# A change to a kernel

A Trainium2 kernel in raw Bass. Each change is traced through the code before it is run; then its result is given, and at the end why.

## The inputs

The reference program's inputs, by name, type and shape:

~~~text
L0_attn_a_x: float32 [2, 1024, 256]
L0_attn_a_Wq: float32 [256, 256]
L0_attn_a_Wk: float32 [256, 64]
L0_attn_a_Wv: float32 [256, 64]
L0_attn_a_Wo: float32 [256, 256]
L0_attn_a_b_out: float32 [256]
L0_attn_b_W_in: float32 [768, 256]
L0_attn_b_b_in: float32 [768]
L0_attn_b_W_out: float32 [256, 256]
L0_attn_b_b_out: float32 [256]
L0_ffn_Wr: float32 [256, 4]
L0_ffn_br: float32 [4]
L0_ffn_Wg: float32 [4, 256, 1024]
L0_ffn_Wu: float32 [4, 256, 1024]
L0_ffn_Wd: float32 [4, 1024, 256]
L1_attn_a_Wq: float32 [256, 256]
L1_attn_a_bq: float32 [256]
L1_attn_a_Wk: float32 [256, 256]
L1_attn_a_bk: float32 [256]
L1_attn_a_Wv: float32 [256, 256]
L1_attn_a_bv: float32 [256]
L1_attn_a_Wo: float32 [256, 256]
L1_attn_a_bo: float32 [256]
L1_attn_b_Wq: float32 [256, 256]
L1_attn_b_bq: float32 [256]
L1_attn_b_Wk: float32 [64, 256]
L1_attn_b_bk: float32 [64]
L1_attn_b_Wv: float32 [64, 256]
L1_attn_b_bv: float32 [64]
L1_attn_b_Wo: float32 [256, 256]
L1_attn_b_bo: float32 [256]
L1_ffn_gate_w: float32 [256, 8]
L1_ffn_w_gate: float32 [8, 256, 176]
L1_ffn_w_up: float32 [8, 256, 176]
L1_ffn_w_down: float32 [8, 176, 256]
L1_ffn_sw_gate: float32 [256, 352]
L1_ffn_sw_up: float32 [256, 352]
L1_ffn_sw_down: float32 [352, 256]
~~~

## The kernel

This version passes the check below. Parts that the changes do not touch are left out, as marked.

~~~python
from contextlib import ExitStack
import concourse.bass as bass
from concourse import mybir
ALU = mybir.AluOpType
ACT = mybir.ActivationFunctionType
AX_X = mybir.AxisListType.X
F32 = mybir.dt.float32
BF16 = mybir.dt.bfloat16
U32 = mybir.dt.uint32
P = 128
D = 256
FT = D // P
NB, SEQ = 2, 1024
NTOK = NB * SEQ
NT = NTOK // P
BT = SEQ // P
NG = NT // 4
LN_EPS = 1e-5
L1_TILES = 2 * NT + 8 - 1
RING = 3
# ... lines 21 to 28 stand in the diff
GROUPS = [(0,), (1,), (2, 3), (4,), (5,), (6,), (7,), (8,), (9,), (10, 11)]
MAX_STEPS = [(0, i, h) for i in range(4) for h in (0, 2)] + [(1, i, h) for i in range(4, 8) for h in range(GQ)]
SLOTS = 3
ST_BANK, ACC_BANK, TURN_BANK = 4, 6, 7
# ... lines 33 to 37 left out
class Core:
    def __init__(self, nc, ctx):
        self.nc, self.ctx, self.shared, self.counted = nc, ctx, {}, {}
        self.x = self.sb("x_res", [P, NT, D], F32)
        self.yn = self.sb("y_norm", [P, NT, D], F32)
        self.yt = self.sb("y_t", [P, FT, NTOK], F32)
        self.cx_pad = self.sb("ctx", [P, NT * D + D], F32)
        self.cx = self.cx_pad[:, 0:NT * D]
        self.stats = self.sb("ln_stats", [P, NT, 6], F32)
        self.mv = self.sb("ln_mv", [P, NT, 2], F32)
        self.rstd = self.sb("ln_rstd", [P, NT], F32)
        self.vareps = self.sb("ln_vareps", [P, NT], F32)
        self.mhalf = self.sb("minus_half", [P, NT], F32)
        self.half = self.sb("plus_half", [P, NT], F32)
        self.identf = self.sb("identf", [P, P], F32)
        self.identb = self.sb("identb", [P, P], BF16)
        self.region = {"w": self.sb("region_w", [P, 24576], F32), "a": self.sb("region_a", [P, 11450], F32)}
        self.psum = ctx.enter_context(nc.psum_tensor("psum", [P, 8, 512], F32))
        self.bank = [self.psum[:, i, :] for i in range(8)]
        self.sorted = nc.dram_tensor("sorted_rows", [L1_TILES * P, D], F32, kind="Internal").ap()
        self.results = nc.dram_tensor("result_rows", [L1_TILES * P, D], F32, kind="Internal").ap()
        self.zeros_out = self.sem("zeros_out")
    def sb(self, name, shape, dt):
        return self.ctx.enter_context(self.nc.sbuf_tensor(name, shape, dt))
    def sem(self, name):
        return self.ctx.enter_context(self.nc.semaphore(name))
# ... lines 64 to 67 left out
class Carve:
    def __init__(self, region, at=0):
        self.region, self.at = region, at
    def take(self, free, dt=F32, parts=P):
        n = 1
        for f in free:
            n *= f
        words = n if dt == F32 else (n + 1) // 2
        v = self.region[0:parts, self.at:self.at + words]
        self.at += words
        assert self.at <= self.region.shape[1], self.at
        if dt != F32:
            v = v.bitcast(dt)
        if len(free) == 2:
            v = v.rearrange("p (a b) -> p a b", a=free[0])
        if len(free) == 3:
            v = v.rearrange("p (a b c) -> p a b c", a=free[0], b=free[1])
        return v
# ... lines 86 to 88 left out
class Counted:
    def __init__(self, sem, base):
        self.sem, self.base = sem, base
    def at(self, n):
        return n + self.base if self.base else n
class Stage:
    def count(self, c, kind, **totals):
        counted = []
        for name, total in totals.items():
            key = f"{kind}_{name}"
            sem, base = c.counted.get(key) or (c.sem(key), 0)
            counted.append(Counted(sem, base))
            c.counted[key] = (sem, base + total)
        return counted
# ... lines 103 to 109 left out
class Start(Stage):
    def __init__(self, c, x, identf, identb):
        self.c, self.x_dram, self.identf, self.identb = c, x, identf, identb
        self.x_in = [c.sem(f"x_in{g}") for g in range(NG)]
        self.const_in = c.sem("const_in")
        self.consts = c.sem("consts_set")
        self.zeros = c.cx_pad[:, NT * D:NT * D + D]
    def sync(self, sp):
# ... lines 118 to 122 left out
        sp.dma_start(c.identb[:, :], self.identb).then_inc(self.const_in, 16)
# ... lines 124 to 138 left out
class LayerNorm(Stage):
    def __init__(self, c, k, before):
        self.c, self.k, self.before = c, k, before
        self.stat = c.shared_sem("ln_stat")
        self.aggr = c.shared_sem("ln_aggr")
        self.veps = c.shared_sem("ln_veps")
        self.rstd = c.shared_sem("ln_rstd")
        self.norm = c.shared_sem("ln_norm")
        self.turned = c.shared_sem("ln_turned")
        self.yt0 = c.shared_sem("ln_yt0")
        self.yt1 = c.shared_sem("ln_yt1")
# ... lines 150 to 154 left out
    def vector(self, dve):
# ... lines 156 to 162 left out
        def normalize(g):
            dve.wait_ge(self.rstd, NG * k + g + 1)
            for t in range(4 * g, 4 * g + 4):
                dve.tensor_scalar(c.yn[:, t, :], c.x[:, t, :], c.mv[:, t, 0:1], c.rstd[:, t:t + 1],
                                  ALU.subtract, ALU.mult).then_inc(self.norm, 1)
        def copies(g):
# ... lines 169 to 208 left out
class Project(Stage):
    def __init__(self, c, k, source, w, before):
        self.c, self.k, self.source, self.w, self.before = c, k, source, w, before
        self.turned = c.shared_sem("project_turned")
        self.ot0 = c.shared_sem("project_ot0")
        self.ot1 = c.shared_sem("project_ot1")
        self.prod = c.shared_sem("project_prod")
        self.added = c.shared_sem("project_added")
    def tensor(self, pe):
# ... lines 218 to 227 left out
        def multiply(g):
            pe.wait_ge(self.ot0, NG * k + g + 1)
            pe.wait_ge(self.ot1, NG * k + g + 1)
            for q in range(4):
# ... lines 232 to 237 left out
                mm.then_inc(self.prod, 1)
# ... lines 239 to 255 left out
    def finish_vector(self, dve, g):
# ... lines 257 to 259 left out
        for t in range(4 * g, 4 * g + 4):
            dve.wait_ge(self.prod, NT * k + t + 1)
            dve.tensor_tensor(c.x[:, t, :], c.bank[t % 4][:, 0:D], c.x[:, t, :], ALU.add).then_inc(self.added, 1)
        dve.wait_ge(self.added, NT * k + 4 * g + 4)
    def region_free(self, sp):
        sp.wait_ge(self.added, NT * (self.k + 1))
# ... lines 266 to 281 stand in the diff
        r = Carve(c.region["a"])
        self.wo = r.take([FT, D])
# ... lines 284 to 293 stand in the diff
        self.rden = r.take([4, GQ])
        yn, yt = Carve(c.yn.rearrange("p t d -> p (t d)")), Carve(c.yt[:, 0, :])
        self.qp_words = [at.take([GQ * SEQ // 2]) for at in (yn, yn, yt)]
        self.qp = [words.bitcast(BF16).rearrange("p (h t) -> p h t", h=GQ) for words in self.qp_words]
        both = r.at
        self.w = r.take([FT, 3 * P])
        self.cos = r.take([BT, hd])
        self.sin = r.take([BT, hd])
        self.bias = r.take([3 * P])
        cx = Carve(c.cx)
        self.rot = [cx.take([QK_COLS]) for _ in range(2)]
        self.rotb = [cx.take([QK_COLS]) for _ in range(2)]
        self.qk = [cx.take([QK_COLS]) for _ in range(4)]
        self.rest = [cx.take([512]) for _ in range(2)]
        self.parts = [r.take([3, 512], BF16) for _ in range(3)]
        r = Carve(c.region["a"], both)
# ... lines 310 to 324 stand in the diff
        self.m_in = [self.m_in0, self.m_in1]
    def all_parts_out(self, eng):
        for s in self.parts_out:
# ... lines 328 to 331 left out
    def every_unit(self, eng, unit, ahead=1):
        unit(0, 0, left=self.units - 1)
        rounds = (self.units - 1 - ahead) // SLOTS
        with eng.Fori(0, rounds) as k:
            for i in range(1, SLOTS + 1):
# ... lines 337 to 343 left out
    def turned_out(self, u, half):
        if half == 0:
            return u * 4 + 3
        return u * 4 + (4 if isinstance(u, int) and u == self.units - 1 else 6)
    def sync(self, sp):
        d, hd = self.dram, self.hd
        for dst, src in ((self.w, d["w"].rearrange("(f p) n -> p f n", p=P)),
                         (self.cos, d["tables"][0].rearrange("(t p) n -> p t n", p=P)),
                         (self.sin, d["tables"][1].rearrange("(t p) n -> p t n", p=P)),
                         (self.bias, d["bias"].partition_broadcast(P))):
            sp.dma_start(dst, src).then_inc(self.w_in.sem, 16)
        for dst, src in ((self.wo, d["wo"].rearrange("(f p) n -> p f n", p=P)),
# ... lines 356 to 374 stand in the diff
            b, at = divmod(512 * g, SEQ)
            rows = P if f < FT else QK_COLS - D
            if f < FT:
                dst = self.q_dram[:, b * D + P * f:b * D + P * f + P, at:at + 512]
            else:
                dst = self.k_dram[:, b * rows:b * rows + rows, at:at + 512]
            sp.wait_ge(self.part1.sem, self.part1.at(n + 1))
            sp.wait_ge(self.part2.sem, self.part2.at(n + 1))
            sp.wait_ge(self.part3.sem, self.part3.at(n + 1))
            sp.dma_start(dst.rearrange("a f t -> f a t"), self.parts[n % 3][0:rows, :, :])\
# ... lines 385 to 403 stand in the diff
                self.side_loads.pop(0)(sp)
        self.every_unit(sp, unit, ahead=2)
        if self.late_loads:
            sp.wait_ge(self.pv.sem, self.pv.at(self.units * len(COLS)))
        for late in self.late_loads:
            late(sp)
    def gpsimd(self, pool):
        c, hd = self.c, self.hd
# ... lines 412 to 428 stand in the diff
        v_flat = self.v.rearrange("p u b d -> p (u b d)")
        def copy_v(u, slot):
# ... lines 431 to 441 stand in the diff
                    pool.wait_ge(self.exp.sem, self.exp.at(u * len(STEPS) + (s + 1)))
                    pool.nop(nofuse=True)
# ... lines 444 to 452 stand in the diff
        heads = QK_COLS // hd
        by_head = lambda z: z.rearrange("p (n d) -> p n d", d=hd)
        dve.wait_ge(self.w_in.sem, self.w_in.at(64))
        if hd != 8:
            dve.tensor_tensor(self.cos, self.cos, self.sin, ALU.add).then_inc(self.rotm.sem, 1)
        def rotate(t):
# ... lines 459 to 465 left out
            dve.wait_ge(self.prod.sem, self.prod.at(t + 1))
# ... lines 467 to 470 left out
            if hd == 8:
                h = hd // 2
                dve.tensor_tensor(aa, z, cos, ALU.mult).then_inc(self.rotm.sem, 1)
                dve.tensor_tensor(bb[:, :, 0:h], z[:, :, h:hd], over(self.sin[:, bt, 0:h], 1, heads),
                                  ALU.mult).then_inc(self.rotm.sem, 1)
                dve.tensor_tensor(bb[:, :, h:hd], z[:, :, 0:h], over(self.sin[:, bt, h:hd], 1, heads),
                                  ALU.mult).then_inc(self.rotm.sem, 1)
                dve.tensor_copy(v, zv).then_inc(self.v_done.sem, 1)
                dve.wait_ge(self.rotm.sem, self.rotm.at(3 * t + 3))
                dve.tensor_tensor(out, aa, bb, ALU.add).then_inc(self.qk_done.sem, 1)
            else:
                dve.tensor_tensor(aa, z, by_head(self.bias[:, 0:QK_COLS]), ALU.add).then_inc(self.rotm.sem, 1)
                dve.tensor_tensor(v, zv, by_head(self.bias[:, QK_COLS:3 * P]), ALU.add).then_inc(self.v_done.sem, 1)
                dve.wait_ge(self.rotm.sem, self.rotm.at(t + 2))
                dve.tensor_tensor(out, aa, cos, ALU.mult).then_inc(self.qk_done.sem, 1)
# ... lines 486 to 488 left out
        def cut_first(n):
            z, parts, rest = of(n)
# ... lines 491 to 493 left out
            dve.tensor_tensor(rest, z, parts[:, 0, :], ALU.subtract).then_inc(self.rest_done.sem, 1)
        def cut_second(n):
            z, parts, rest = of(n)
            dve.wait_ge(self.part2.sem, self.part2.at(n + 1))
            dve.tensor_tensor(parts[:, 2, :], rest, parts[:, 1, :], ALU.subtract).then_inc(self.part3.sem, 1)
# ... lines 499 to 508 left out
        def maxima(u, k0, k1):
            for k in range(k0, k1):
                half, i, h = MAX_STEPS[k]
# ... lines 512 to 536 stand in the diff
                dve.wait_ge(self.m_in[half].sem, self.m_in[half].at(u * 16))
            dve.tensor_copy(self.mrows[half][0:3 * GQ, :],
                            c.bank[TURN_BANK][0:3 * GQ, 0:256].bitcast(BF16)).then_inc(self.m_chain.sem, 1)
        def normalize(u, half):
            z = c.bank[TURN_BANK].rearrange("p (i h e) -> p i h e", i=4, e=32)
            at = u * (GQ * hd) + (u // self.nkv) * (BT * D - D) + 4 * half * D
            dst = c.cx_pad[:, bass.ds(at, 4 * D)].rearrange("p (i n) -> p i n", i=4)[:, :, 0:GQ * hd]
            dve.wait_ge(self.tb.sem, self.tb.at(self.turned_out(u, half)))
            dve.reciprocal(self.rden, z[:, :, :, hd]).then_inc(self.den.sem, 1)
            dve.wait_ge(self.den.sem, self.den.at(u * 2 + half + 1))
            dve.tensor_tensor(dst.rearrange("p i (h d) -> p i h d", d=hd), z[:, :, :, 0:hd],
                              over(self.rden, 3, hd), ALU.mult).then_inc(self.drained.sem, 1)
        def unit(u, slot, left):
# ... lines 550 to 556 stand in the diff
            if left:
                maxima(u + 1, 2, 4)
# ... lines 559 to 575 stand in the diff
        dve.wait_ge(self.biased.sem, self.biased.at(NT))
    def scalar(self, act):
        c = self.c
        def first(n):
# ... lines 580 to 597 left out
        def acc_out(u, half):
            act.wait_ge(self.pv.sem, self.pv.at(u * len(COLS) + (len(COLS) if half else 4)))
# ... lines 600 to 602 left out
        def unit(u, slot, left):
            first = isinstance(u, int) and u == 0
            for s, (i, j, col) in enumerate(STEPS):
                act.wait_ge(self.st.sem, self.st.at(u * len(STEPS) + s + 1))
                if not (first and col < P_RING):
                    act.wait_ge(self.pv.sem, self.pv.at(u * len(COLS) + (col + 1 - P_RING)))
# ... lines 609 to 617 left out
    def tensor(self, pe):
        c, hd = self.c, self.hd
        pe.wait_ge(self.w_in.sem, self.w_in.at(64))
# ... lines 621 to 632 left out
        for g in range(NG):
            self.ln.ready(pe, g)
            for t in range(4 * g, 4 * g + 4):
                if t >= 4:
                    pe.wait_ge(self.rotm.sem, self.rotm.at(3 * (t - 3) if hd == 8 else t - 2))
# ... lines 638 to 640 left out
                                   start=(f == 0), stop=(f == FT - 1))
                mm.then_inc(self.prod.sem, 1)
            if g:
                turn(g - 1)
# ... lines 645 to 674 stand in the diff
                pe.wait_ge(self.drained.sem, self.drained.at(u * 2 - 1))
            for i in range(4):
                mm = pe.transpose(c.bank[TURN_BANK].bitcast(BF16)[:, P * i:P * i + P], self.mparts[half][:, i, :],
                                  c.identb[:, :])
            mm.then_inc(self.tb.sem, 1)
        def turn_out(u, half):
            pe.wait_ge(self.acc_out.sem, self.acc_out.at(u * 2 + half + 1))
            if half and not (isinstance(u, int) and u == self.units - 1):
                pe.wait_ge(self.m_chain.sem, self.m_chain.at(u * 2 + 4))
            elif half:
                pe.wait_ge(self.drained.sem, self.drained.at(u * 2 + 1))
            elif isinstance(u, int) and u == 0:
                pe.wait_ge(self.m_chain.sem, self.m_chain.at(2))
# ... lines 688 to 693 left out
        def scores(u, s, slot, first):
            i, j, col = STEPS[s]
            if s == 0 or s == 10:
                rows_in = self.m_in[0 if s == 0 else 1]
                pe.wait_ge(rows_in.sem, rows_in.at((u + 1) * 16))
# ... lines 699 to 706 stand in the diff
            for col in group:
                half, j = COLS[col]
                if col == 0:
                    pe.wait_ge(self.vp_in.sem, self.vp_in.at(u + 1))
                if col == 4 or (col == 0 and not first):
# ... lines 712 to 715 left out
                lo = max(j - 4 * half, 0)
                for h in range(GQ):
                    mm = pe.matmul(c.bank[ACC_BANK][32 * h:32 * h + 32, P * lo:512], self.vp[slot][:, j, :],
                                   self.p[col % P_RING][:, h, lo:4, :], start=(j == 0), stop=(j == 4 * half + 3))
                mm.then_inc(self.pv.sem, 1)
        def maxima_at(s, first, left):
            if first:
                steps = [(0, k) for k in range(12, len(MAX_STEPS))] + [(1, k) for k in range(len(MAX_STEPS))]
                lo, hi = (2 * i if i < 8 else 16 + -(-(i - 8) * 5 // 7) for i in (s, s + 1))
                return steps[lo:hi]
            if not left or s not in MAX_AT or MAX_AT.index(s) >= len(MAX_STEPS):
                return []
            return [(1, MAX_AT.index(s))]
        def unit(u, slot, left):
# ... lines 730 to 745 stand in the diff
                    elif not first:
                        values(u - 1, VALUES_AT[s], (slot - 1) % SLOTS, False)
        for k in range(8):
            max_scores(0, k, 0)
        pe.wait_ge(self.rest_done.sem, self.rest_done.at(3 * NG))
        turn_max(0, 0)
        for k in range(8, 12):
            max_scores(0, k, 0)
        self.every_unit(pe, unit)
        values(self.units - 1, GROUPS[-1], (self.units - 1) % SLOTS, False)
        turn_out(self.units - 1, 1)
    def source(self, t, f):
        return self.c.cx[:, D * t + P * f:D * t + P * f + P]
    def finished(self, pe, g):
        if g == 0:
            pe.wait_ge(self.drained.sem, self.drained.at(2 * self.units))
class Routing(Stage):
    def __init__(self, c, kind, ln, experts, top, w, bias, const, carve, **more):
        self.c, self.ln, self.e, self.top, self.dram_w, self.dram_b = c, ln, experts, top, w, bias
# ... lines 765 to 775 left out
        self.z, self.pr, self.left, self.eq, self.place = t(), t(), t(), t(), t()
# ... lines 777 to 800 left out
    def sync(self, sp):
        sp.dma_start(self.w, self.dram_w.rearrange("(f p) e -> p f e", p=P)).then_inc(self.w_in.sem, 16)
        if self.dram_b is not None:
            sp.dma_start(self.b, self.dram_b.partition_broadcast(P)).then_inc(self.w_in.sem, 16)
        q = self.const
        for dst, src in ((self.lower, q["lower"]), (self.ones, q["ones"]),
                         (self.edges, q["edges"].partition_broadcast(P)),
                         (self.numbers, q["numbers"][0:self.tiles].partition_broadcast(P))):
            sp.dma_start(dst, src).then_inc(self.const_in.sem, 16)
    def w_loaded(self, eng):
        eng.wait_ge(self.w_in.sem, self.w_in.at(32 if self.dram_b is not None else 16))
# ... lines 812 to 814 left out
    def tensor(self, pe):
# ... lines 816 to 822 left out
        mm.then_inc(self.prod.sem, 1)
# ... lines 824 to 826 left out
        mm.then_inc(self.prod.sem, 1)
    def scalar(self, act):
        act.wait_ge(self.prod.sem, self.prod.at(1))
# ... lines 830 to 836 left out
    def choose(self, dve):
# ... lines 838 to 842 left out
        dve.wait_ge(self.prod.sem, self.prod.at(2))
# ... lines 844 to 849 left out
        dve.tensor_tensor(self.z, self.z, wide(self.s), ALU.subtract).then_inc(self.shifted.sem, 1)
# ... lines 851 to 855 left out
        left = self.pr
        for k in range(self.top):
# ... lines 858 to 863 left out
            if k + 1 < self.top:
# ... lines 865 to 867 left out
                left = self.left
# ... lines 869 to 872 left out
    def count_before(self, pe):
        e, before = self.e, self.c.bank[3]
        pe.wait_ge(self.const_in.sem, self.const_in.at(64))
        pe.wait_ge(self.hits.sem, self.hits.at(1))
        pe.matmul(before[:, 0:NT * e], self.lower, self.hitb.rearrange("p t e -> p (t e)"), start=True, stop=False,
                  skip_group_check=True)
        pe.matmul(before[:, NT * e:NT * e + e], self.ones, self.hitb[:, NT - 1, :], start=False, stop=False,
                  skip_group_check=True)
# ... lines 881 to 887 left out
        before = self.c.bank[3][:, 0:e * (NT + 1)].rearrange("p (t e) -> p t e", e=e)
# ... lines 889 to 926 left out
    def finish_vector(self, dve, g):
        c = self.c
        dve.wait_ge(self.gathered[g].sem, self.gathered[g].at(64 * self.top))
        for k, done in enumerate(self.added):
            for t in range(4 * g, 4 * g + 4):
                dve.scalar_tensor_tensor(out=c.x[:, t, :], in0=self.back[k][:, t, :], scalar=self.weight[k][:, t:t + 1],
                                         in1=c.x[:, t, :], op0=ALU.mult, op1=ALU.add).then_inc(done.sem, 1)
            dve.wait_ge(done.sem, done.at(4 * g + 4))
    def done(self, eng, g):
# ... lines 936 to 938 left out
class Routed(Routing):
    def __init__(self, c, ln, experts, weights, w, bias, const, carve):
        tiles = NT + experts - 1
        super().__init__(
            c, "routed", ln, experts, 1, w, bias, const, carve, y_in=16 * tiles, y_turned=tiles, y_set=tiles,
            gprod=2 * tiles, uprod=2 * tiles, silu=2 * tiles, h_done=2 * tiles, h_turned=2 * tiles, ht0=tiles,
            ht1=tiles, down=tiles, o_set=tiles, o_out=16 * tiles, gathered0=64, gathered1=64, gathered2=64,
            gathered3=64, added=NT)
        (self.y_in, self.y_turned, self.y_set, self.gprod, self.uprod, self.silu, self.h_done, self.h_turned,
         self.ht0, self.ht1, self.down, self.o_set, self.o_out, *gathered, added) = self.more
        self.gathered, self.added, self.back = gathered, [added], [c.yn]
        self.weights, self.hidden = weights, weights.hidden // experts
        self.wg, self.wu = weights.wg, weights.wu
        self.wd = weights.wd.rearrange("p j d -> p (j d)")
        assert self.hidden == 1024
        r = carve
        self.y = r.take([D])
        self.yt = r.take([FT, P])
        self.g = r.take([self.hidden])
        self.h = r.take([self.hidden])
        self.ht = r.take([self.hidden // P, P])
        self.o = r.take([D])
# ... lines 961 to 965 left out
    def sync(self, sp):
# ... lines 967 to 969 left out
        def load(k):
            sp.dma_start(self.y, c.sorted[bass.ds(k * P, P), :]).then_inc(self.y_in.sem, 16)
        def store(k):
            sp.wait_ge(self.o_set.sem, self.o_set.at(k + 1))
            sp.dma_start(c.results[bass.ds(k * P, P), :], self.o).then_inc(self.o_out.sem, 16)
# ... lines 975 to 1087 left out
class TopTwo(Routing):
    def __init__(self, c, ln, experts, weights, w, const, carve):
# ... lines 1090 to 1106 left out
        take = lambda free: [r.take(free) for _ in range(RING)]
# ... lines 1108 to 1152 left out
        for slot in self.o_out:
            eng.wait_ge(slot.sem, slot.at(16 * (self.tiles // RING)))
    def shared_steps(self, groups, up, down):
        m = self.weights.shared_tiles
        lo, hi = groups[0] * m, groups[-1] * m + m
# ... lines 1158 to 1162 left out
    def tensor(self, pe):
# ... lines 1164 to 1178 left out
        def shared_down(n):
# ... lines 1180 to 1184 left out
            for q in range(4):
                mm = pe.matmul(c.bank[4 + q // 2][:, D * (q % 2):D * (q % 2) + D], self.sh[n % 3][0:m, P * q:P * q + P],
                               w.sd[0:m, j, :], start=(j == 0 and q % 2 == 0), stop=(j == w.shared_tiles - 1),
                               skip_group_check=True)
# ... lines 1189 to 1307 left out
class KeyedSum(Stage):
    def __init__(self, c, name, ln, w, bias, cos, sin, wo, bias_out):
        self.c, self.ln = c, ln
        self.dram = (w, bias, cos, sin, wo, bias_out)
        r = Carve(c.region["a"])
        self.w = r.take([FT, 3 * D])
        self.bias = r.take([3 * D])
        self.cos = r.take([BT, P])
        self.sin = r.take([BT, P])
        self.wo = r.take([FT, D])
        self.bias_out = r.take([D])
        self.k = r.take([NT, D])
        self.ta = [r.take([2, P]) for _ in range(2)]
        self.tb = [r.take([2, P]) for _ in range(2)]
        self.ws = [r.take([FT, D]) for _ in range(NB)]
        self.ones = r.take([1])
        self.ss = r.take([NT])
        self.norm = r.take([NT])
        self.rnorm = r.take([NT])
        (self.w_in, self.prod, self.lin, self.v_done, self.cosm, self.sinm, self.rot, self.square, self.root,
         self.floor, self.rec, self.kv, self.sums, self.scaled, self.xy, self.biased, self.one) = (
            c.sem(f"{name}_{n}") for n in
            "w_in prod lin v_done cosm sinm rot square root floor rec kv sums scaled xy biased one".split())
    def sync(self, sp):
        w, bias, cos, sin, wo, bias_out = self.dram
        for dst, src in ((self.w, w.rearrange("(f p) n -> p f n", p=P)), (self.bias, bias.partition_broadcast(P)),
                         (self.cos, cos.rearrange("(t p) n -> p t n", p=P)),
                         (self.sin, sin.rearrange("(t p) n -> p t n", p=P)),
                         (self.wo, wo.rearrange("(f p) n -> p f n", p=P)),
                         (self.bias_out, bias_out.partition_broadcast(P))):
# ... lines 1338 to 1446 left out
class LinearAttention(Stage):
    HEAD = 16
    EPS = 1e-6
    def __init__(self, c, name, ln, wq, wkv, bq, bkv, wo, bo, decay, block, member, at):
        self.c, self.ln = c, ln
        self.dram = (wq, wkv, bq, bkv, wo, bo, decay, block, member)
        r = Carve(c.region["a"])
        self.wq = r.take([FT, D])
        self.wkv = r.take([FT, 2 * D])
        self.wo = r.take([FT, D])
        self.bq = r.take([FT])
        self.bkv = r.take([2 * D])
        self.bo = r.take([D])
        self.decay = r.take([BT])
        self.block = r.take([P])
        self.member = r.take([P // self.HEAD])
        self.kt = [r.take([D]) for _ in range(2)]
        self.nh = P // self.HEAD
        self.bd = [r.take([FT, P + self.nh]) for _ in range(NB)]
        self.den = [r.take([FT, self.nh]) for _ in range(2)]
        self.rden = [r.take([FT, self.nh]) for _ in range(2)]
        self.k = r.take([NT, D])
        r = Carve(c.region["w"], at)
        self.v = r.take([NT, FT, P + 1])
        self.qt = r.take([FT, NTOK])
        (self.w_in, self.qprod, self.q_done, self.kvprod, self.k_lin, self.v_done, self.k_done, self.one,
         self.sums, self.bd_done, self.outp, self.dn, self.rc, self.rd, self.o_done, self.biased) = (
            c.sem(f"{name}_{n}") for n in
            "w_in qprod q_done kvprod k_lin v_done k_done one sums bd_done outp dn rc rd o_done biased".split())
    def sync(self, sp):
        wq, wkv, bq, bkv, wo, bo, decay, block, member = self.dram
        for dst, src in ((self.wq, wq.rearrange("(f p) n -> p f n", p=P)),
# ... lines 1479 to 1482 left out
            sp.dma_start(dst, src).then_inc(self.w_in, 16)
    W_IN = 9 * 16
    def gpsimd(self, pool):
        c = self.c
        pool.wait_ge(self.w_in, self.W_IN)
# ... lines 1488 to 1491 left out
    def tensor(self, pe):
        c, nh = self.c, self.nh
        pe.wait_ge(self.w_in, self.W_IN)
# ... lines 1495 to 1529 left out
    def scalar(self, act):
        c = self.c
        act.wait_ge(self.w_in, self.W_IN)
        for g in range(NG):
            for o in range(FT):
                act.wait_ge(self.qprod, FT * g + o + 1)
                act.activation(self.qt[:, o, 512 * g:512 * g + 512], c.bank[o][:, :], ACT.Relu,
                               bias=self.bq[:, o:o + 1]).then_inc(self.q_done, 1)
    def vector(self, dve):
        c, nh = self.c, self.nh
        dve.wait_ge(self.w_in, self.W_IN)
        halves = lambda z: z.rearrange("p (f e) -> p f e", f=FT)
        for t in range(NT):
# ... lines 1543 to 1550 left out
            dve.tensor_scalar(self.k[:, t, :], self.kt[t % 2], 0.0, self.decay[:, t % BT:t % BT + 1], ALU.max,
                              ALU.mult).then_inc(self.k_done, 1)
        for b in range(NB):
            dve.wait_ge(self.sums, b + 1)
            for f in range(FT):
                z = c.bank[4 + b][:, D * f:D * f + P + 1]
                dve.tensor_tensor(self.bd[b][:, f, 0:P], z[:, 0:P], self.block, ALU.mult).then_inc(self.bd_done, 1)
                dve.tensor_scalar(self.bd[b][:, f, P:P + nh], self.member, z[:, P:P + 1], None,
                                  ALU.mult).then_inc(self.bd_done, 1)
        for t in range(NT):
# ... lines 1561 to 1564 left out
            dve.tensor_scalar(den, z[:, :, P:P + nh], decay, self.EPS, ALU.mult, ALU.add).then_inc(self.dn, 1)
# ... lines 1566 to 1568 left out
            dve.tensor_scalar(den, rden, decay, None, ALU.mult).then_inc(self.rd, 1)
            dve.wait_ge(self.rd, t + 1)
            dve.tensor_tensor(c.cx[:, D * t:D * t + D].rearrange("p (f h e) -> p f h e", f=FT, h=nh),
                              z[:, :, 0:P].rearrange("p f (h e) -> p f h e", h=nh), over(den, 3, self.HEAD),
                              ALU.mult).then_inc(self.o_done, 1)
# ... lines 1574 to 1578 left out
class Weights(Stage):
    def __init__(self, c, name, wg, wu, wd, hidden):
        self.c, self.hidden, self.dram = c, hidden, (wg, wu, wd)
        r = Carve(c.region["w"])
        self.nj = hidden // P
        self.wg, self.wu, self.wd = r.take([FT, hidden]), r.take([FT, hidden]), r.take([self.nj, D])
        self.end = r.at
        self.loaded = c.sem(name + "_loaded")
# ... lines 1587 to 1589 left out
    def loads(self):
        wg, wu, wd = self.dram
        return [lambda sp, dst=dst, src=src: sp.dma_start(dst, src).then_inc(self.loaded, 16)
# ... lines 1593 to 1597 left out
class SharedWeights(Stage):
    def __init__(self, c, name, wgu, wd, sg, su, sd):
        self.ln = None
        self.c, self.dram = c, (wgu, wd, sg, su, sd)
        self.experts, self.hidden, self.shared = wd.shape[0], wd.shape[1], sd.shape[0]
        self.shared_tiles = -(-self.shared // P)
        r = Carve(c.region["w"])
        self.wgu = r.take([FT, self.experts * 2 * self.hidden])
        self.wd0, self.wd1 = r.take([self.experts * D]), r.take([self.experts * D])
        self.sg, self.su, self.sd = r.take([FT, self.shared]), r.take([FT, self.shared]), r.take([self.shared_tiles, D])
        self.end = r.at
        self.loaded = c.sem(name + "_loaded")
        self.padded = c.sem(name + "_padded")
# ... lines 1611 to 1615 left out
    def sync(self, sp):
# ... lines 1617 to 1620 left out
        rest = self.hidden - P
        by_expert = lambda v: v.rearrange("p (e d) -> p e d", d=D)
        for dst, src in ((self.sg, sg.rearrange("(f p) n -> p f n", p=P)), (self.su, su.rearrange("(f p) n -> p f n", p=P)),
# ... lines 1624 to 1630 left out
            sp.dma_start(dst, src).then_inc(self.loaded, 16)
    def wait(self, eng):
        eng.wait_ge(self.loaded, 16 * 7)
class After(Stage):
    def __init__(self, stage):
        self.stage = stage
    def sync(self, sp):
        self.stage.region_free(sp)
class Finish(Stage):
    def __init__(self, c, out, before):
        self.c, self.out, self.before, self.out_done = c, out, before, c.sem("out_done")
# ... lines 1642 to 1653 left out
def build(nc, t, out):
    with ExitStack() as ctx:
# ... lines 1656 to 1670 left out
            p = Project(c, counts["project"], mixer.source, w, mixer.finished)
            counts["project"] += 1
            stages.append(p)
            last[0] = p
# ... lines 1675 to 1681 stand in the diff
            ln = begin(name)
            m = TopTwo(c, ln, n, weights, t[w], t, Carve(c.region["a"]))
            stages.append(m)
            last[0] = m
        def routed(name, weights, n, w, bias):
            ln = begin(name)
            m = Routed(c, ln, n, weights, t[w], t[bias], t, Carve(c.region["a"]))
# ... lines 1689 to 1720 left out
        def _(sp):
# ... lines 1722 to 1724 left out
        def _(pool):
# ... lines 1726 to 1728 left out
        def _(act):
# ... lines 1730 to 1732 left out
        def _(pe):
# ... lines 1734 to 1736 left out
        def _(dve):
# ... lines 1738 to 1804 left out
~~~

## The check

Each version is built for the chip and then run in the instruction-level simulator with its race detector on. The run must end, and the outputs must be finite and agree with the reference within bounds. A version can fail by a data race, a semaphore race, a deadlock, NaN or inf, wrong values, a read of memory that it has not written, or a refusal by the build. The simulator fills memory that was never written with NaN and refuses most reads of bytes that still belong to an earlier tile.

## Change 1, to the kernel above

~~~diff
--- before.py
+++ after.py
@@ -21,8 +21,6 @@
 GQ = 4
 QK_COLS = D + D // GQ
 NEG = -1e30
-KROWS = 96
-SROWS = KROWS + 3
 COLS = [(half, j) for half in range(2) for j in range(4 * half + 4)]
 STEPS = [(i, j, c) for c, (half, j) in enumerate(COLS) for i in range(max(j, 4 * half), 4 * half + 4)]
 LAST_STEP = [max(s for s, step in enumerate(STEPS) if step[2] == c) for c in range(len(COLS))]
@@ -266,16 +264,19 @@
     def done(self, eng, g):
         eng.wait_ge(self.added, NT * self.k + 4 * g + 4)
 class Attention(Stage):
-    def __init__(self, c, name, ln, hd, w, wo, tables, bias, bias_out, mask_q, side_loads, late_loads):
+    def __init__(self, c, name, ln, hd, w, wo, tables, bias, bias_out, mask_q, identb, side_loads, late_loads):
         self.c, self.ln, self.hd = c, ln, hd
         self.nkv = D // GQ // hd
         self.units = NB * self.nkv
         self.scale = float(hd) ** -0.5
         self.side_loads, self.late_loads = side_loads, late_loads
-        self.dram = dict(w=w, wo=wo, tables=tables, bias=bias, bias_out=bias_out, mq=mask_q)
-        pairs = [(a, b) for a in range(3) for b in range(3)]
-        self.terms = pairs if hd == 8 else [(a, b) for a, b in pairs if a + b <= 2]
-        assert len(self.terms) * hd <= KROWS
+        self.dram = dict(w=w, wo=wo, tables=tables, bias=bias, bias_out=bias_out, mq=mask_q, identb=identb)
+        self.terms = [(a, b) for a in range(3) for b in range(3) if a + b <= 2]
+        self.krows = len(self.terms) * hd
+        self.srows = self.krows + 3
+        self.max_at = 64 if self.srows <= 64 else 0
+        self.copies = (0, 64) if self.max_at else (0,)
+        assert self.srows <= P
         nc = c.nc
         self.q_dram = nc.dram_tensor(name + "_q", [3, NB * D, SEQ], BF16, kind="Internal").ap()
         self.k_dram = nc.dram_tensor(name + "_k", [3, NB * D // GQ, SEQ], BF16, kind="Internal").ap()
@@ -284,10 +285,11 @@
         self.v = r.take([self.units, BT, hd])
         self.bias_out = r.take([D])
         self.mq = r.take([P], BF16)
+        self.mq_low = r.take([P], BF16)
+        self.ident_low = r.take([P], BF16)
         self.kp = [r.take([SEQ], BF16) for _ in range(SLOTS)]
         self.vp = [r.take([BT, 32]) for _ in range(SLOTS)]
         self.mparts = [r.take([4, P], BF16) for _ in range(2)]
-        self.mx = [r.take([4, GQ]) for _ in range(2)]
         self.mneg = [r.take([4, GQ]) for _ in range(2)]
         self.mrest = [r.take([4, GQ]) for _ in range(2)]
         self.mrows = [r.take([512], BF16) for _ in range(2)]
@@ -310,15 +312,17 @@
         self.acc = r.take([512])
         r = Carve(c.region["w"], P_AT)
         self.p = [r.take([GQ, 4, P]) for _ in range(P_RING)]
-        u, n = self.units, len(self.terms)
+        u = self.units
+        self.slot_pads = 3 if self.max_at else 5
         (self.w_in, self.wo_in, self.q_in, self.k_in, self.prod, self.rotm, self.qk_done, self.v_done,
          self.turned, self.part1, self.rest_done, self.part2, self.part3, self.parts_out0, self.parts_out1, self.parts_out2,
          self.pads, self.vp_in, self.max_prod, self.max_done, self.m_neg, self.m_chain, self.m_in0, self.m_in1,
          self.st, self.exp, self.masked, self.pv, self.acc_out, self.tb, self.den, self.drained, self.biased) = \
-            self.count(c, "attn", w_in=64, wo_in=48, q_in=16 * n * u, k_in=48 * u, prod=NT, rotm=3 * NT if hd == 8 else NT + 1,
+            self.count(c, "attn", w_in=64, wo_in=16 * (5 if self.max_at else 3),
+            q_in=16 * len(self.terms) * len(self.copies) * u, k_in=48 * len(self.copies) * u, prod=NT, rotm=3 * NT if hd == 8 else NT + 1,
             qk_done=NT, v_done=NT, turned=3 * NG, part1=3 * NG, rest_done=3 * NG, part2=3 * NG, part3=3 * NG,
-            parts_out0=16 * NG, parts_out1=16 * NG, parts_out2=16 * NG, pads=2 + 5 * SLOTS, vp_in=u, max_prod=len(MAX_STEPS) * u,
-            max_done=len(MAX_STEPS) * u, m_neg=10 * u, m_chain=2 * u, m_in0=16 * u, m_in1=16 * u,
+            parts_out0=16 * NG, parts_out1=16 * NG, parts_out2=16 * NG, pads=2 + self.slot_pads * SLOTS, vp_in=u, max_prod=len(MAX_STEPS) * u,
+            max_done=len(MAX_STEPS) * u, m_neg=8 * u, m_chain=2 * u, m_in0=16 * u, m_in1=16 * u,
             st=len(STEPS) * u, exp=len(STEPS) * u, masked=BT * u, pv=len(COLS) * u, acc_out=2 * u, tb=4 * u, den=2 * u,
             drained=2 * u, biased=NT)
         self.parts_out = [self.parts_out0, self.parts_out1, self.parts_out2]
@@ -356,19 +360,24 @@
                          (self.bias_out, d["bias_out"].partition_broadcast(P)),
                          (self.mq, d["mq"])):
             sp.dma_start(dst, src).then_inc(self.wo_in.sem, 16)
+        if self.max_at:
+            sp.dma_start(self.mq_low[64:P], d["mq"][0:64, :]).then_inc(self.wo_in.sem, 16)
+            sp.dma_start(self.ident_low[64:P], d["identb"][0:64, :]).then_inc(self.wo_in.sem, 16)
         def load(u, slot):
-            for n, (a, b) in enumerate(self.terms):
-                src = self.q_dram[a, bass.ds(u * (GQ * hd), GQ * hd), :].rearrange("(h d) t -> d h t", d=hd)
-                sp.dma_start(self.qp[slot][hd * n:hd * n + hd, :, :], src).then_inc(self.q_in.sem, 16)
-            row = 0
-            for a in range(3):
-                n = sum(1 for term in self.terms if term[0] == a)
-                sp.dma_start(self.kp[slot][row:row + hd * n, :], self.k_dram[0:n, bass.ds(u * hd, hd), :])\
-                    .then_inc(self.k_in.sem, 16)
-                row += hd * n
+            for at in self.copies:
+                row = at
+                for a in range(3):
+                    n = sum(1 for term in self.terms if term[0] == a)
+                    q = self.q_dram[a, bass.ds(u * (GQ * hd), GQ * hd), :].rearrange("(h d) t -> d h t", d=hd)
+                    for m in range(n):
+                        sp.dma_start(self.qp[slot][row + hd * m:row + hd * m + hd, :, :], q)\
+                            .then_inc(self.q_in.sem, 16)
+                    sp.dma_start(self.kp[slot][row:row + hd * n, :], self.k_dram[0:n, bass.ds(u * hd, hd), :])\
+                        .then_inc(self.k_in.sem, 16)
+                    row += hd * n
         def load_max(u, half, slot):
             sp.wait_ge(self.m_chain.sem, self.m_chain.at(u * 2 + half + 1))
-            sp.dma_start(self.qp[slot][KROWS:SROWS, :, 512 * half:512 * half + 512],
+            sp.dma_start(self.qp[slot][self.krows:self.srows, :, 512 * half:512 * half + 512],
                          self.mrows[half][0:3 * GQ, :]).then_inc(self.m_in[half].sem, 16)
         for n in range(3 * NG):
             g, f = divmod(n, 3)
@@ -385,19 +394,19 @@
                 .then_inc(self.parts_out[n % 3].sem, 16)
             if n == 3 * NG // NB - 1:
                 self.first_parts_out(sp)
-                sp.wait_ge(self.pads.sem, self.pads.at(2 + 5 * 2))
+                sp.wait_ge(self.pads.sem, self.pads.at(2 + self.slot_pads * 2))
                 load(0, 0)
-        sp.wait_ge(self.q_in.sem, self.q_in.at(16 * len(self.terms)))
-        sp.wait_ge(self.k_in.sem, self.k_in.at(48))
+        sp.wait_ge(self.q_in.sem, self.q_in.at(16 * len(self.terms) * len(self.copies)))
+        sp.wait_ge(self.k_in.sem, self.k_in.at(48 * len(self.copies)))
         load(1, 1)
         load_max(0, 0, 0)
         self.all_parts_out(sp)
-        sp.wait_ge(self.pads.sem, self.pads.at(2 + 5 * SLOTS))
+        sp.wait_ge(self.pads.sem, self.pads.at(2 + self.slot_pads * SLOTS))
         def unit(u, slot, left):
+            load_max(u, 1, slot)
             if left > 1:
                 sp.wait_ge(self.max_prod.sem, self.max_prod.at((u + 1) * len(MAX_STEPS) + 1))
                 load(u + 2, (slot + 2) % SLOTS)
-            load_max(u, 1, slot)
             if left:
                 load_max(u + 1, 0, (slot + 1) % SLOTS)
             if isinstance(u, int) and self.side_loads:
@@ -412,17 +421,20 @@
         self.ln.ready(pool, NG - 1)
         pads = [(parts, 0.0) for parts in self.mparts]
         for slot in range(SLOTS):
-            pads += [(self.vp[slot], 0.0), (self.vp[slot][:, :, hd:hd + 1], 1.0),
-                     (self.kp[slot][64:KROWS, :], 0.0), (self.kp[slot][KROWS:SROWS, :], 1.0),
-                     (self.qp_words[slot][64:SROWS, :], 0.0)]
+            pads += [(self.vp[slot], 0.0), (self.vp[slot][:, :, hd:hd + 1], 1.0)]
+            if self.max_at:
+                pads += [(self.kp[slot][32:64, :], 1.0)]
+            else:
+                pads += [(self.kp[slot][64:self.krows, :], 0.0), (self.kp[slot][self.krows:self.srows, :], 1.0),
+                         (self.qp_words[slot][64:self.srows, :], 0.0)]
         for n, (rows, value) in enumerate(pads):
-            if n == 12:
+            if n == 2 + self.slot_pads * 2:
                 pool.wait_ge(self.prod.sem, self.prod.at(NT))
             if n:
                 pool.wait_ge(self.pads.sem, self.pads.at(n))
             pool.memset(rows, value).then_inc(self.pads.sem, 1)
         pool.wait_ge(self.pads.sem, self.pads.at(len(pads)))
-        pool.wait_ge(self.wo_in.sem, self.wo_in.at(48))
+        pool.wait_ge(self.wo_in.sem, self.wo_in.at(16 * (5 if self.max_at else 3)))
         for t in range(NT):
             self.ln.normed(pool, t)
             pool.tensor_tensor(c.x[:, t, :], c.x[:, t, :], self.bias_out, ALU.add).then_inc(self.biased.sem, 1)
@@ -431,11 +443,25 @@
             pool.tensor_copy(self.vp[slot][:, :, 0:hd],
                              v_flat[:, bass.ds(u * (BT * hd), BT * hd)].rearrange("p (b d) -> p b d", d=hd))\
                 .then_inc(self.vp_in.sem, 1)
+        def split_max(u, half):
+            neg, rest = self.mneg[half], self.mrest[half]
+            part = [self.mparts[half][:, :, GQ * i:GQ * i + GQ] for i in range(3)]
+            done = u * 8 + 4 * half
+            pool.wait_ge(self.max_done.sem, self.max_done.at(u * len(MAX_STEPS) + (8 if half == 0 else len(MAX_STEPS))))
+            if not (isinstance(u, int) and u == 0):
+                pool.wait_ge(self.m_chain.sem, self.m_chain.at(u * 2 + half - 1))
+            pool.nop(nofuse=True)
+            pool.tensor_copy(part[0], neg).then_inc(self.m_neg.sem, 1)
+            pool.wait_ge(self.m_neg.sem, self.m_neg.at(done + 1))
+            pool.tensor_tensor(rest, neg, part[0], ALU.subtract).then_inc(self.m_neg.sem, 1)
+            pool.wait_ge(self.m_neg.sem, self.m_neg.at(done + 2))
+            pool.nop(nofuse=True)
+            pool.tensor_copy(part[1], rest).then_inc(self.m_neg.sem, 1)
+            pool.wait_ge(self.m_neg.sem, self.m_neg.at(done + 3))
+            pool.tensor_tensor(part[2], rest, part[1], ALU.subtract).then_inc(self.m_neg.sem, 1)
+            pool.wait_ge(self.m_neg.sem, self.m_neg.at(done + 4))
         def unit(u, slot, left):
-            if left:
-                if not (isinstance(u, int) and u == 0):
-                    pool.wait_ge(self.pv.sem, self.pv.at(u * len(COLS)))
-                copy_v(u + 1, (slot + 1) % SLOTS)
+            first = isinstance(u, int) and u == 0
             for s, (i, j, col) in enumerate(STEPS):
                 if i == j:
                     p = self.p[col % P_RING][:, :, i % 4, :]
@@ -444,9 +470,19 @@
                     pool.affine_select(p, p, pattern=[[0, GQ], [1, P]],
                                        channel_multiplier=-1, base=0, compare_op=ALU.is_ge, fill=0.0)\
                         .then_inc(self.masked.sem, 1)
+                if s == 0 and first:
+                    split_max(0, 1)
+                if s == 9 and left:
+                    if not first:
+                        pool.wait_ge(self.pv.sem, self.pv.at(u * len(COLS) - (len(COLS) - 1)))
+                    copy_v(u + 1, (slot + 1) % SLOTS)
+                    split_max(u + 1, 0)
+            if left:
+                split_max(u + 1, 1)
         pool.wait_ge(self.v_done.sem, self.v_done.at(NT))
-        pool.wait_ge(self.pads.sem, self.pads.at(2 + 5 * SLOTS))
+        pool.wait_ge(self.pads.sem, self.pads.at(2 + self.slot_pads * SLOTS))
         copy_v(0, 0)
+        split_max(0, 0)
         self.every_unit(pool, unit)
     def vector(self, dve):
         c, hd = self.c, self.hd
@@ -512,25 +548,13 @@
                 n = (i + 1) * P
                 both = c.psum[:, 2 * (k % 2):2 * (k % 2) + 2, :]
                 if half == 0:
-                    src, dst = both[:, :, 0:n], self.mx[0][:, i, h:h + 2]
+                    src, dst = both[:, :, 0:n], self.mneg[0][:, i, h:h + 2]
                 else:
-                    src, dst = both.rearrange("p a b -> p (a b)")[:, 0:n], self.mx[1][:, i - 4, h:h + 1]
+                    src, dst = both.rearrange("p a b -> p (a b)")[:, 0:n], self.mneg[1][:, i - 4, h:h + 1]
                 dve.wait_ge(self.max_prod.sem, self.max_prod.at(u * len(MAX_STEPS) + k + 1))
-                dve.tensor_reduce(dst, src, AX_X, ALU.max).then_inc(self.max_done.sem, 1)
-        def split_max(u, half):
-            neg, rest = self.mneg[half], self.mrest[half]
-            part = [self.mparts[half][:, :, GQ * i:GQ * i + GQ] for i in range(3)]
-            done = u * 10 + 5 * half
-            dve.wait_ge(self.max_done.sem, self.max_done.at(u * len(MAX_STEPS) + (8 if half == 0 else len(MAX_STEPS))))
-            dve.tensor_scalar(neg, self.mx[half], -1.0, None, ALU.mult).then_inc(self.m_neg.sem, 1)
-            dve.wait_ge(self.m_neg.sem, self.m_neg.at(done + 1))
-            dve.tensor_copy(part[0], neg).then_inc(self.m_neg.sem, 1)
-            dve.wait_ge(self.m_neg.sem, self.m_neg.at(done + 2))
-            dve.tensor_tensor(rest, neg, part[0], ALU.subtract).then_inc(self.m_neg.sem, 1)
-            dve.wait_ge(self.m_neg.sem, self.m_neg.at(done + 3))
-            dve.tensor_copy(part[1], rest).then_inc(self.m_neg.sem, 1)
-            dve.wait_ge(self.m_neg.sem, self.m_neg.at(done + 4))
-            dve.tensor_tensor(part[2], rest, part[1], ALU.subtract).then_inc(self.m_neg.sem, 1)
+                if k in (0, 8) and not (isinstance(u, int) and u == 0):
+                    dve.wait_ge(self.m_neg.sem, self.m_neg.at(u * 8 - (4 if k == 0 else 0)))
+                dve.tensor_reduce(dst, src, AX_X, ALU.max, negate=True).then_inc(self.max_done.sem, 1)
         def rows_out(u, half):
             dve.wait_ge(self.tb.sem, self.tb.at(self.turned_max(u, half)))
             if not (isinstance(u, int) and u == 0):
@@ -550,7 +574,6 @@
             first = isinstance(u, int) and u == 0
             if first:
                 maxima(0, 8, len(MAX_STEPS))
-                split_max(0, 1)
             if left:
                 maxima(u + 1, 0, 2)
             rows_out(u, 1)
@@ -559,17 +582,13 @@
             if not first:
                 normalize(u - 1, 1)
             if left:
-                maxima(u + 1, 4, 8)
-                split_max(u + 1, 0)
-                maxima(u + 1, 8, 10)
+                maxima(u + 1, 4, 10)
             normalize(u, 0)
             if left:
                 maxima(u + 1, 10, 11)
                 rows_out(u + 1, 0)
                 maxima(u + 1, 11, len(MAX_STEPS))
-                split_max(u + 1, 1)
         maxima(0, 0, 8)
-        split_max(0, 0)
         rows_out(0, 0)
         self.every_unit(dve, unit)
         normalize(self.units - 1, 1)
@@ -645,30 +664,36 @@
         turn(NG - 1)
         pe.wait_ge(self.v_done.sem, self.v_done.at(NT))
         pe.wait_ge(self.rotm.sem, self.rotm.at(3 * NT if hd == 8 else NT + 1))
-        pe.wait_ge(self.wo_in.sem, self.wo_in.at(48))
+        pe.wait_ge(self.wo_in.sem, self.wo_in.at(16 * (5 if self.max_at else 3)))
         def max_scores(u, k, slot):
             half, i, h = MAX_STEPS[k]
             qp, kp = self.qp[slot], self.kp[slot]
             if k == 0:
-                pe.wait_ge(self.q_in.sem, self.q_in.at((u + 1) * (16 * len(self.terms))))
-                pe.wait_ge(self.k_in.sem, self.k_in.at((u + 1) * 48))
+                pe.wait_ge(self.q_in.sem, self.q_in.at((u + 1) * (16 * len(self.terms) * len(self.copies))))
+                pe.wait_ge(self.k_in.sem, self.k_in.at((u + 1) * (48 * len(self.copies))))
             if not (isinstance(u, int) and u == 0 and k < 2):
                 pe.wait_ge(self.max_done.sem, self.max_done.at(u * len(MAX_STEPS) + (k - 1)))
+            lo_row, hi_row = self.max_at, self.max_at + self.krows
             for b in range(2):
                 bank = c.bank[2 * (k % 2) + b]
                 head = h + b if half == 0 else h
-                q = qp[0:KROWS, head, P * i:P * i + P]
+                q = qp[lo_row:hi_row, head, P * i:P * i + P]
                 lo = 512 * b * half
                 n = min(512, (i + 1) * P - lo)
                 diag = half == 0 or b == 1
-                mm = pe.matmul(bank[:, 0:n], q, kp[0:KROWS, lo:lo + n], start=True, stop=not diag,
+                mm = pe.matmul(bank[:, 0:n], q, kp[lo_row:hi_row, lo:lo + n], start=True, stop=not diag,
                                skip_group_check=True)
-                if diag:
+                if diag and self.max_at:
+                    pe.matmul(bank[:, n - P:n], self.ident_low[64:P], self.mq_low[64:P], start=False, stop=False,
+                              skip_group_check=True)
+                    mm = pe.matmul(bank[:, n - 64:n], c.identb[64:P, :], self.mq[64:P, 64:P], start=False, stop=True,
+                                   skip_group_check=True)
+                elif diag:
                     mm = pe.matmul(bank[:, n - P:n], c.identb[:, :], self.mq, start=False, stop=True,
                                    skip_group_check=True)
             mm.then_inc(self.max_prod.sem, 1)
         def turn_max(u, half):
-            pe.wait_ge(self.m_neg.sem, self.m_neg.at(u * 10 + (5 * half + 5)))
+            pe.wait_ge(self.m_neg.sem, self.m_neg.at(u * 8 + (4 * half + 4)))
             if half:
                 pe.wait_ge(self.m_chain.sem, self.m_chain.at(u * 2 + 1))
             elif not (isinstance(u, int) and u == 0):
@@ -699,8 +724,8 @@
             if not (first and s < 2):
                 pe.wait_ge(self.exp.sem, self.exp.at(u * len(STEPS) + (s - 1)))
             bank = c.bank[ST_BANK + s % 2]
-            mm = pe.matmul(bank[:, :], self.kp[slot][0:SROWS, P * j:P * j + P],
-                           self.qp[slot][0:SROWS, :, P * i:P * i + P],
+            mm = pe.matmul(bank[:, :], self.kp[slot][0:self.srows, P * j:P * j + P],
+                           self.qp[slot][0:self.srows, :, P * i:P * i + P],
                            start=True, stop=True)
             mm.then_inc(self.st.sem, 1)
         def values(u, group, slot, first):
@@ -730,16 +755,16 @@
             first = isinstance(u, int) and u == 0
             for s in range(len(STEPS)):
                 scores(u, s, slot, first)
-                if s == (8 if first else 2):
+                for unit_ahead, k in maxima_at(s, first, left):
+                    max_scores(u + unit_ahead, k, (slot + unit_ahead) % SLOTS)
+                if s == (9 if first else 2):
                     turn_max(u, 1)
                 if s == 6 and not first:
                     turn_out(u - 1, 1)
-                if s == 15:
+                if s == 16:
                     turn_out(u, 0)
-                if s == (18 if first else 17) and left:
+                if s == 20 and left:
                     turn_max(u + 1, 0)
-                for unit_ahead, k in maxima_at(s, first, left):
-                    max_scores(u + unit_ahead, k, (slot + unit_ahead) % SLOTS)
                 if s in VALUES_AT:
                     if s >= LAG:
                         values(u, VALUES_AT[s], slot, first)
@@ -1675,7 +1700,7 @@
         def attention(name, hd, w, wo, tables, bias, bias_out, side_loads=(), late_loads=()):
             ln = begin(name)
             a = Attention(c, name, ln, hd, t[w], t[wo], (t[tables + "_cos"], t[tables + "_sin"]), t[bias], t[bias_out],
-                          t["mask_q"], side_loads, late_loads)
+                          t["mask_q"], t["identb"], side_loads, late_loads)
             stages.append(a)
             project(name, a, lambda tt, f: a.wo[:, f, :])
         def top_two(name, weights, n, w):
~~~

### Trace

1. Hunks in order, with what each touches.
   - `KROWS` and `SROWS` go.
   - `Attention.__init__`: `terms` is always 6 pairs. `krows`, `srows`, `max_at` and `copies` are new.
   - Region "a": `mq_low` and `ident_low` added, `mx` removed.
   - Counts: `wo_in`, `q_in`, `k_in`, `pads` and `m_neg` (10 to 8 per unit).
   - `sync`: two more constant loads, `load` writes one or two copies, and `load_max` targets `krows:srows` and precedes `load`.
   - `gpsimd`: new pads. `split_max` arrives here, and `copy_v` moves to s = 9.
   - `vector`: negated reduce straight into `mneg`, with waits on `m_neg`. `split_max` is gone.
   - `tensor`: `max_scores` uses rows from `max_at` and a mask in two halves. `turn_max` and `turn_out` steps move, and `max_scores` is issued before `turn_max`.
   - `build` passes `t["identb"]`.

2. Shapes. hd = 8 gives krows = 48, srows = 51, max_at = 64, copies (0, 64). hd = 16 gives 96, 99, 0, (0,). Does every row that is read get written? For hd = 8, `scores` reads rows 0:51. Rows 0:48 come from `load`, `kp` rows 48:51 from `(self.kp[slot][32:64, :], 1.0)`, and `qp` rows 48:51 from `load_max`. `max_scores` reads 64:112, which is the second copy. All are written.

3. Pads. The waits are 2 + 3·2 = 8 for slots 0 and 1, and 11 for all. Slot 2 lies in `yt`; the pool waits `prod.at(NT)` at n = 8, before the slot 2 pads, and the load of slot 2 follows pads 11. For hd = 16 the constant is 12, as before. Ordered.

4. Space in region "a": growth is 128 − 32 = 96 words. Total in words: wo 512, v 1024, bias_out 256, three masks 192, kp 1536, vp 768, mparts 512, mneg and mrest 64, mrows 512, rden 16, so 5392. Then w 768, cos and sin at most 256, bias 384 and parts 2304 give 9104 of 11450. It fits.

5. Mask halves. `ident_low[64:P]` with `mq_low[64:P]` adds mask rows 0..63 over 128 columns. `c.identb[64:P, :]` with `mq[64:P, 64:P]` adds rows 64..127 on the last 64 columns. If the mask is causal with queries on rows, columns below 64 of those rows are not masked, so nothing is lost. All three matmuls into the bank use row tile 64, so the Trainium skill's PSUM warning on different row tiles in one bank is not met. `scores` (rows 0:51) writes banks 4 and 5, not 0 to 3.

6. Load counts. Per unit q_in is 16·6·2 = 192 and k_in 96 for hd = 8. `load(1,1)` waits for the whole of load 0. `load(u+2)` waits `max_prod` (u+1)·24+1, whose matmul has itself waited for all of load u+1. No mixed counts.

7. Pool `split_max`. Completed m_neg counts are 8u+4 and 8u+8. DVE at k = 0 waits 8u−4, the end of split_max(u−1, 0), and at k = 8 waits 8u, the end of split_max(u−1, 1). The `mparts` reuse waits m_chain 2u+half−1, which is rows_out(u−1, half). These protect `mneg` and `mparts`.

8. Does the pool block in unit 0? After the select at s = 0 it runs `split_max(0, 1)`, waiting max_done 24. MAX_STEPS has 4·2 + 4·4 = 24 entries. PE prelude issues k = 0..11. `maxima_at` in the first unit uses a list of (0, 12..23), then (1, 0..23). With `2 * i if i < 8`, step s takes entries 2s and 2s+1:
   - s = 0: (0,12), (0,13)
   - s = 5: entries 10, 11 = (0,22), (0,23)
   - s = 6: entries 12, 13 = (1,0), (1,1)
   - s = 7: entries 14, 15 = (1,2), (1,3)
   - s = 8: lo = 16 + 0 = 16, hi = 16 + 1 = 17, so entry 16 = (1,4)

   All of unit 0 is issued by s = 5, and DVE reduces it with `maxima(0, 8, len(MAX_STEPS))`, so max_done reaches 24 and the pool proceeds to m_neg 8.

9. Can PE carry out s = 6, 7, 8? `max_scores` waits `max_done.at(u * len(MAX_STEPS) + (k - 1))`:
   - (1,0) waits 23, (1,1) waits 24: met.
   - (1,2) waits 25, (1,3) waits 26: these need reductions (1,0) and (1,1).
   - (1,4) waits 27: this needs reduction (1,2).

   DVE in unit 0 runs `maxima(0, 8, 24)`, `maxima(u + 1, 0, 2)`, `rows_out(u, 1)`, and only then `maxima(u + 1, 2, 4)`. After `maxima(1, 0, 2)` max_done is 26. So (1,2) and (1,3) issue, and 27 lies behind `rows_out(0, 1)`.

10. What does `rows_out(0, 1)` wait for? `dve.wait_ge(self.tb.sem, self.tb.at(self.turned_max(u, half)))`. The body of `turned_max` is left out. The tb increments run turn_max(0,0) = 1, turn_max(0,1) = 2, turn_out(0,0) = 3; the printed `return u * 4 + 3` for the half 0 output agrees, leaving 2 for turn_max(0,1). The copy reads the transposed result, so its wait must be for that.

11. Where is `turn_max(0, 1)` issued now? The loop reads `scores(...)`, then `for unit_ahead, k in maxima_at(...)`, then `if s == (9 if first else 2): turn_max(u, 1)`. In unit 0 it comes after the `max_scores` calls of s = 8, which include (1,4). Formerly it was at s = 8 and ahead of those calls.

    The cycle, with values:
    - PE at s = 8, before `max_scores(1, 4)`: max_done ≥ 27, stands at 26.
    - DVE at `rows_out(0, 1)`: tb ≥ 2, stands at 1.
    - tb 2 comes only from PE at s = 9; max_done 27 comes only from DVE after `rows_out(0, 1)`.

12. Could another path break it? Only `maxima` on DVE increments `max_done`, and the DVE stream is one program. The `u == 0 and k < 2` exemption does not cover u = 1. `every_unit` calls unit 0 with a Python integer and left = units − 1, so the first-unit list applies for both hd values. Nothing in timing alters this. Should PE already stall earlier on a `values` wait whose lines are omitted, it would not get past s = 8 either.

13. Other places. In later units the turn is at s = 2 and `MAX_AT` is left out, so that order cannot be judged. The end-of-unit `split_max(u+1, 1)` follows exp of step 35, and PE at s = 1 already waits for that exp, so `turn_max(u, 1)` at s = 2 only adds a stall. `load_max(u, 1)` ahead of `load(u+2)` waits m_chain 2u+2, which needs no part of load u+2.

14. Weighing. Rows, counts, space and the mask split close. The swap of `max_scores` and `turn_max`, with the move from 8 to 9, leaves a two-engine cycle in the first attention unit on every schedule, before any attention output is stored. The forecast is a hang, PE waiting for max_done 27 and DVE for tb 2.

Verdict before the run: it deadlocks (chance of passing: 4 in 100).

### Result

The version deadlocked.

~~~text
DeadlockException: Deadlock detected!
simulate(): machine quiescent with 39 timeline(s) still parked — deadlock:
  core 0 I-1028: parked on SemWait { wait: SyncWait { sync_type: semaphore, id: 143, ant_name: Some("attn_exp"), wait_mode: sem_ge_imm, wait_value: Some(10), wait_reg: None }, receive_overhead_ns: 8 }
  core 0 I-14868: parked on SemWait { wait: SyncWait { sync_type: semaphore, id: 147, ant_name: Some("attn_tb"), wait_mode: sem_ge_imm, wait_value: Some(2), wait_reg: None }, receive_overhead_ns: 7 }
  core 0 I-164: parked on SemWait { wait: SyncWait { sync_type: semaphore, id: 139, ant_name: Some("attn_m_chain"), wait_mode: sem_ge_imm, wait_value: Some(2), wait_reg: None }, receive_overhead_ns: 0 }
  core 0 I-3082: parked on SemWait { wait: SyncWait { sync_type: semaphore, id: 142, ant_name: Some("attn_st"), wait_mode: sem_ge_imm, wait_value: Some(10), wait_reg: None }, receive_overhead_ns: 8 }
[cut]
~~~

## Trying a fix

Step 11 found it: `attn_tb` 2 is DVE's `rows_out(0, 1)`; `attn_st` 10 puts PE after `scores` at s = 8. The message is cut. Likewise `max_scores(1, 13)` at s = 20 needs max_done 36, behind `turn_max(1, 0)`. Turns must come first; `MAX_AT` is unseen, so the old steps return.

~~~diff
--- before.py
+++ after.py
@@ -756,14 +756,14 @@
             for s in range(len(STEPS)):
                 scores(u, s, slot, first)
-                for unit_ahead, k in maxima_at(s, first, left):
-                    max_scores(u + unit_ahead, k, (slot + unit_ahead) % SLOTS)
-                if s == (9 if first else 2):
+                if s == (8 if first else 2):
                     turn_max(u, 1)
                 if s == 6 and not first:
                     turn_out(u - 1, 1)
-                if s == 16:
+                if s == 15:
                     turn_out(u, 0)
-                if s == 20 and left:
+                if s == (18 if first else 17) and left:
                     turn_max(u + 1, 0)
+                for unit_ahead, k in maxima_at(s, first, left):
+                    max_scores(u + unit_ahead, k, (slot + unit_ahead) % SLOTS)
                 if s in VALUES_AT:
                     if s >= LAG:
~~~

At s = 8 the turn needs m_neg 8 and m_chain 1, both reachable, so tb 2 frees DVE before (1,4). At s = 18 the turn needs m_neg 12, whose max_done 32 comes from scores issued by s = 12. The order of tb increments is unchanged and no space is added. The remaining risk is a fault hidden behind the hang: a race around the moved split, or a left-out `values` wait meeting the blocked Pool. A pass is more likely than not. Chance of passing: 80 in 100.

The patched version passed the check.

The pass confirms that the patched order ends the hang in the simulator; it was not run on a chip. It cures the cycle but gives up the later turn steps and the calls ahead of them; the split on the Pool stays. "Turns must come first" is too strong: behind the calls at s = 7, where waits reach only 26, `turn_max(0, 1)` would also break the first cycle. Restoring 15 and 17 guesses at `MAX_AT`; no run tested these alone.

## Why change 1 failed

The deciding rule, from the code, is that each engine's in-order stream stops at an unmet wait. A turn on PE therefore has to precede any `max_scores` call whose wait counts reductions that DVE makes only after the `rows_out` or `normalize` fed by that turn. Before the change `turn_max(0, 1)` stood at s = 8 ahead of the `max_scores` calls of that step, and `turn_max(1, 0)` stood at s = 18, two steps before `max_scores(1, 13)`. A chip would hang too; the Trainium skill on debugging hangs lists unsatisfiable semaphore waits as a cause.

The trace in hindsight. Steps 9 to 11 decided it, and they hold. Step 10 inferred tb 2 with the body of `turned_max` left out; the message prints that value.

The trace missed the second cycle in the first unit: entry 25 of the list, (1, 13), falls at s = 20 and waits 36 against 35. Step 13 looked only at later units, although this one could be counted from printed lines. No run showed it alone, since the first cycle stops PE earlier; the patched version removes both. Step 13's open doubt about the order in later units stays open, because the patched version puts the turns ahead of the calls again.

To carry over. When a turn is moved after or behind `max_scores` calls on PE, compare each call's `max_done` value with the number of reductions DVE issues before the `rows_out` or `normalize` that needs that turn. Repeat the count for every such turn, in the first unit and in later ones, because one cycle can hide the next.
